# A change to a kernel

A Trainium2 kernel in raw Bass. Each change is traced through the code before it is run; then its result is given, and at the end why.

## The kernel

This version passes the check below. Parts that the changes do not touch are left out, as marked.

~~~python
import concourse.bass as bass
from concourse import mybir
from contextlib import ExitStack
def gnn_kernel(nc, x, src, dst, edge_attr, edge_weight, weight, bias, eps, out):
    fp32, int32, int16 = mybir.dt.float32, mybir.dt.int32, mybir.dt.int16
    ALU, ACT, AX = mybir.AluOpType, mybir.ActivationFunctionType, mybir.AxisListType
    N, D = x.shape
    E = src.shape[0]
    P = 128
    CHUNKS = 8
    SUPER = CHUNKS * P
    WINDOW_BITS = 6
    WINDOW = 1 << WINDOW_BITS
    RING = 4
    ROUNDS = -(-E // (SUPER * RING))
    S = ROUNDS * RING
    FULL, REST = divmod(E, SUPER)
# ... lines 18 to 26 stand in the diff
    LAST_P, LAST_T = divmod(N, T)
    LAST_P16 = LAST_P // 16 * 16
    ACC = NP + WINDOW
    PER_BANK = 512 // D
# ... lines 31 to 50 stand in the diff
        def sb(name, shape, dt=fp32):
            return ctx.enter_context(nc.sbuf_tensor(name, shape, dt))
        edge_w = sb("edge_w", [P, S, CHUNKS])
        edge_ends = sb("edge_ends", [P, S, 2, CHUNKS], int16)
        place = sb("place", [P, DENSE_GROUPS, P, CHUNKS], int32)
        place_w = sb("place_w", [P, DENSE_GROUPS, P, CHUNKS])
        base_row = sb("base_row", [1, S], int32)
        verdict = sb("verdict", [1, 4 * GROUPS])
        sorted_enough = sb("sorted_enough", [1, 1], int32)
        span_max = sb("span_max", [1, 1], int32)
        iota = sb("iota", [P, WINDOW])
        ident = sb("ident", [P, P])
        w_sb = sb("w_sb", [D, D])
        bias_sb = sb("bias_sb", [P, D])
        eps_sb = sb("eps_sb", [P, 1])
        x_sb = sb("x_sb", [Q, T, D])
        h_sb = sb("h_sb", [Q, T, D])
# ... lines 68 to 76 stand in the diff
        banks = [ctx.enter_context(nc.psum_tensor(f"bank{i}", [P, 512], fp32)) for i in range(8)]
        def group_rows(g):
            n = min(P, S - g * P)
            return n, max(0, min(n, FULL - g * P))
        def prepare():
            LONG = SUPER + P
            cut = [0]
            def part(n, dt=fp32, rows=P):
                cut[0] += n
                return arena[0:rows, cut[0] - n:cut[0]].bitcast(dt)
            raw_src, raw_dst = part(SUPER, int32), part(LONG, int32)
            flat_dst, flat_w, flat_src = part(LONG), part(SUPER), part(SUPER)
            line, low, high = part(SUPER, int32), part(SUPER, int32), part(SUPER, int32)
            apart = part(SUPER)
# ... lines 91 to 97 stand in the diff
            raw_loaded, pads_set = sem("raw_loaded"), sem("pads_set")
            flat_ready, dve_step = sem("flat_ready"), sem("dve_step")
            turned_ready, turned_used = sem("turned_ready"), [sem("turned_used0"), sem("turned_used1")]
            ends_turned, ends_used, raw_used = sem("ends_turned"), sem("ends_used"), sem("raw_used")
            x_pad_set, x_loaded, small_loaded = sem("x_pad_set"), sem("x_loaded"), sem("small_loaded")
            with nc.Block() as block:
                @block.gpsimd
                def _(pool):
# ... lines 106 to 108 left out
                    pool.memset(ident[:, :], 0.0).then_inc(pool_step, 1)
                    pool.wait_ge(pool_step, 2)
                    pool.tensor_copy(iota[:, :], iota_int).then_inc(const_ready, 1)
                    pool.affine_select(out=ident[:, :], in_=ident[:, :], compare_op=ALU.not_equal,
                                       fill=1.0, base=0, pattern=[[-1, P]], channel_multiplier=1)\
                        .then_inc(const_ready, 1)
                    pool.memset(acc[:, :], 0.0).then_inc(const_ready, 1)
                @block.sync
                def _(sp):
                    for g in range(GROUPS):
                        n, full = group_rows(g)
                        if full < n:
                            sp.wait_ge(pads_set, 3)
                        elif g > 0:
                            sp.wait_ge(raw_used, g)
                            sp.wait_ge(turned_ready, 6 * g)
                        e0 = g * P * SUPER
                        for a, rows_in in ((dst, raw_dst), (src, raw_src), (edge_weight, flat_w)):
                            if full:
                                sp.dma_start(rows_in[0:full, 0:SUPER], a[e0:e0 + full * SUPER]
                                             .rearrange("(s e) -> s e", e=SUPER)).then_inc(raw_loaded, 16)
                            if full < n and REST:
                                sp.dma_start(rows_in[full:full + 1, 0:REST], a[FULL * SUPER:E]
                                             .rearrange("(s e) -> s e", s=1)).then_inc(raw_loaded, 16)
                        if g < DENSE_GROUPS:
                            sp.dma_start(raw_dst[:, SUPER:LONG], dst[e0 + SUPER:e0 + SUPER + P * SUPER]
                                         .rearrange("(s e) -> s e", e=SUPER)[:, 0:P]).then_inc(raw_loaded, 16)
                @block.scalar
                def _(act):
                    act.dma_start(w_sb[:, :], weight).then_inc(small_loaded, 16)
                    act.dma_start(bias_sb[:, :], bias.rearrange("(a d) -> a d", a=1)
                                  .to_broadcast([P, D])).then_inc(small_loaded, 16)
# ... lines 141 to 148 left out
                    for g in range(GROUPS):
                        n, _full = group_rows(g)
                        s0, s1 = g * P, g * P + n
                        for a, table in enumerate((edge_ends[:, s0:s1, 0, HALF:], edge_w[:, s0:s1, HALF:],
                                                   edge_ends[:, s0:s1, 1, HALF:])):
                            act.wait_ge(turned_ready, 6 * g + 2 * a + 2)
                            act.activation(table, turned[1][:, :, 0:n].rearrange("p j s -> p s j"),
                                           ACT.Copy).then_inc(turned_used[1], 1)
# ... lines 157 to 159 left out
                def _(pe):
                    pe.wait_ge(const_ready, 3)
                    for g in range(GROUPS):
# ... lines 163 to 166 left out
                        for i in range(3):
                            last = pe.transpose(turned_ends[0:1, i, 0:n], ends[0:n, i:i + 1], ident[0:n, 0:n])
                        last.then_inc(ends_turned, 1)
                        for a, flat in enumerate((flat_dst, flat_w, flat_src)):
                            row = flat[0:n, 0:SUPER].rearrange("s (p j) -> s j p", j=CHUNKS)
                            for half in range(2):
                                if 3 * g + a > 0:
                                    pe.wait_ge(turned_used[half], 3 * g + a)
                                for j in range(HALF):
                                    last = pe.transpose(turned[half][:, j, 0:n],
                                                        row[:, HALF * half + j, :], ident[0:n, 0:n])
                                last.then_inc(turned_ready, 1)
                @block.vector
                def _(dve):
                    steps = [0]
                    def step(instruction):
                        steps[0] += 1
                        instruction.then_inc(dve_step, 1)
                        dve.wait_ge(dve_step, steps[0])
                    dve.memset(ends, 0.0)
                    loads = 0
                    for g in range(GROUPS):
# ... lines 189 to 195 left out
                        loads += 3 * ((full > 0) + (full < n and REST > 0)) + (g < DENSE_GROUPS)
                        dve.wait_ge(raw_loaded, 16 * loads)
                        width = LONG if g < DENSE_GROUPS else SUPER
                        step(dve.tensor_copy(flat_src[0:n, :], raw_src[0:n, :]))
                        step(dve.tensor_copy(flat_dst[0:n, 0:width], raw_dst[0:n, 0:width]))
                        if g < DENSE_GROUPS:
                            step(dve.tensor_tensor(apart, flat_dst[:, 1:SUPER + 1], flat_dst[:, 0:SUPER],
                                                   ALU.subtract))
                            step(dve.tensor_reduce(ends[:, 2:3], apart, AX.X, ALU.min))
                            step(dve.scalar_tensor_tensor(apart, flat_dst[:, APART:SUPER + APART], -1.0,
                                                          flat_dst[:, 0:SUPER], ALU.add, ALU.subtract))
                            step(dve.tensor_reduce(ends[:, 3:4], apart, AX.X, ALU.min))
                            step(dve.tensor_tensor(ends[:, 2:3], ends[:, 2:3], ends[:, 3:4], ALU.min))
                        step(dve.tensor_reduce(ends[0:n, 0:1], flat_dst[0:n, 0:SUPER], AX.X, ALU.min))
                        step(dve.tensor_scalar(flat_dst[0:n, 0:SUPER], flat_dst[0:n, 0:SUPER],
                                               ends[0:n, 0:1], None, ALU.subtract))
                        dve.tensor_reduce(ends[0:n, 1:2], flat_dst[0:n, 0:SUPER], AX.X, ALU.max)\
                            .then_inc(flat_ready, 1)
# ... lines 214 to 225 stand in the diff
                            def by_place(table):
                                return table.rearrange("p (q m) -> p q m", q=CHUNKS)
                            step(dve.tensor_tensor(place[:, g, :, :].rearrange("p m q -> p q m"),
                                                   by_place(line), by_place(low), ALU.bitwise_or))
                            step(dve.tensor_copy(place_w[:, g, :, :].rearrange("p m q -> p q m"),
                                                 by_place(flat_w)))
                        dve.sem_inc(raw_used, 1)
# ... lines 233 to 247 left out
                    step(dve.tensor_scalar(verdict[:, 0:1], verdict[:, 0:1], -1.0, WINDOW - 1.0,
                                           ALU.mult, ALU.add))
                    step(dve.tensor_tensor(span_row, span_row, base_float, ALU.add))
                    for g in range(DENSE_GROUPS):
                        of_group = slice(g * P, g * P + P)
                        order, least, most = (verdict[:, 1 + 3 * g + i:2 + 3 * g + i] for i in range(3))
                        step(dve.tensor_reduce(order, order_row[:, of_group], AX.X, ALU.min))
# ... lines 255 to 261 stand in the diff
        stats = sb("stats", [Q, 3, T])
        acc_turned, acc_used, up_step = sem("acc_turned"), sem("acc_used"), sem("up_step")
        centred, squared = sem("centred"), sem("squared")
        var_ready, std_ready = sem("var_ready"), sem("std_ready")
        rows_ready, rows_stored = sem("rows_ready"), sem("rows_stored")
        in_update = [acc_turned, acc_used, up_step, centred, squared, var_ready, std_ready, rows_ready,
                     rows_stored]
        def update(kind, first=False):
# ... lines 270 to 273 left out
            norm = kind != "hop" and kind != "last"
            with nc.Block() as block:
                if not first:
                    @block.tensor
                    def _(pe):
                        right = w_sb[:, :] if kind == "project" else ident[0:D, 0:D]
                        for i, (t0, t1) in enumerate(tiles):
                            if i >= 4:
                                pe.wait_ge(acc_used, i - 3)
                            for t in range(t0, t1):
                                last = pe.matmul(banks[4 + i % 4][0:Q, (t - t0) * D:(t - t0 + 1) * D],
                                                 acc[:, t:t + (Q - 1) * T + 1:T], right,
                                                 start=True, stop=True)
                            last.then_inc(acc_turned, 1)
                if kind != "last":
                    @block.gpsimd
                    def _(pool):
                        pool.tensor_copy(iota_now[:, :], iota[:, :])
                        pool.tensor_copy(base_now[:, :], base_row[:, :])
                        if not first:
                            pool.wait_ge(acc_turned, len(tiles))
                            pool.memset(acc[:, :], 0.0)
                @block.vector
                def _(dve):
                    steps = [0]
                    def step(instruction):
                        steps[0] += 1
                        instruction.then_inc(up_step, 1)
                        dve.wait_ge(up_step, steps[0])
                    if kind == "last":
                        step(dve.tensor_scalar(eps_sb[:, :], eps_sb[:, :], 1.0, None, ALU.add))
                        step(dve.scalar_tensor_tensor(x_sb[:, :, :], h_sb[:, :, :], eps_sb[0:Q, 0:1],
                                                      x_sb[:, :, :], ALU.mult, ALU.add))
                    i = 0
                    for part in range(PARTS):
                        c0, c1 = cuts[part], cuts[part + 1]
                        while not first and i < len(tiles) and tiles[i][0] < c1:
                            t0, t1 = tiles[i]
                            new = banks[4 + i % 4][0:Q, 0:(t1 - t0) * D].rearrange("p (t d) -> p t d", d=D)
                            xs = x_sb[:, t0:t1, :]
                            dve.wait_ge(acc_turned, i + 1)
                            if kind == "project":
                                step(dve.tensor_tensor(scratch[:, t0:t1, :], new, bias_sb[0:Q, :].unsqueeze(1)
                                                       .to_broadcast([Q, t1 - t0, D]), ALU.add))
                                dve.sem_inc(acc_used, 1)
                                step(dve.scalar_tensor_tensor(xs, scratch[:, t0:t1, :], 0.0, xs,
                                                              ALU.max, ALU.add))
                            elif kind == "hop":
                                step(dve.tensor_copy(h_sb[:, t0:t1, :], new))
                                dve.sem_inc(acc_used, 1)
                            else:
                                step(dve.tensor_tensor(xs, new, xs, ALU.add))
                                dve.sem_inc(acc_used, 1)
                            i += 1
                        if norm:
                            xs, hs = x_sb[:, c0:c1, :], h_sb[:, c0:c1, :]
                            total, mean, var = (stats[:, k, c0:c1] for k in range(3))
                            wide = [Q, c1 - c0, D]
                            step(dve.tensor_reduce(total, xs, AX.X, ALU.add))
                            step(dve.tensor_scalar(mean, total, 1.0 / D, None, ALU.mult))
# ... lines 334 to 337 left out
                    if norm:
                        for part in range(PARTS):
                            c0, c1 = cuts[part], cuts[part + 1]
                            _total, _mean, var = (stats[:, k, c0:c1] for k in range(3))
                            dve.wait_ge(squared, part + 1)
                            step(dve.tensor_reduce(var, scratch[:, c0:c1, :], AX.X, ALU.add))
                            dve.tensor_scalar(var, var, 1.0 / D, LN_EPS, ALU.mult, ALU.add).then_inc(var_ready, 1)
                        for part in range(PARTS):
# ... lines 346 to 348 left out
                            dve.wait_ge(std_ready, part + 1)
# ... lines 350 to 353 left out
                if norm:
                    @block.scalar
                    def _(act):
                        for part in range(PARTS):
                            c0, c1 = cuts[part], cuts[part + 1]
                            act.wait_ge(centred, part + 1)
                            act.activation(scratch[:, c0:c1, :], h_sb[:, c0:c1, :], ACT.Square)\
                                .then_inc(squared, 1)
                        for part in range(PARTS):
                            c0, c1 = cuts[part], cuts[part + 1]
                            act.wait_ge(var_ready, part + 1)
# ... lines 365 to 367 left out
                def _(sp):
                    for part in range(PARTS):
                        c0, c1 = cuts[part], cuts[part + 1]
                        sp.wait_ge(rows_ready, part + 1)
                        if kind != "last":
                            sp.dma_start(h_tiles[:, c0:c1, :], h_sb[:, c0:c1, :]).then_inc(rows_stored, 16)
# ... lines 374 to 380 left out
                    sp.wait_ge(rows_stored, 16 * PARTS * (3 if kind == "last" else 1))
            with nc.Block() as block:
                @block.gpsimd
                def _(pool):
                    for signal in in_update:
                        pool.sem_clear(signal)
# ... lines 387 to 389 left out
        SELECTS = 2
        select = sb("select", [P, SELECTS, CHUNKS, WINDOW])
        idx_staged, dst_staged = sem("idx_staged"), sem("dst_staged")
        gathered = [sem(f"gathered{r}") for r in range(RING)]
        selected, multiplied, added = sem("selected"), sem("multiplied"), sem("added")
        features_loaded = [sem(f"features_loaded{r}") for r in range(RING)]
        summed, messages_ready = sem("summed"), sem("messages_ready")
        pad_set, begun, part_loaded = sem("pad_set"), sem("begun"), sem("part_loaded")
        in_round = [idx_staged, dst_staged, *gathered, selected, multiplied, added, *features_loaded,
                    summed, messages_ready, pad_set, begun, part_loaded]
        def stage_edges(act, i, r, first):
            s = bass.ds(i * RING + (first + r), 1)
            act.activation(src_idx[:, r, :], edge_ends[:, s, 1, :].rearrange("p s j -> p (s j)"),
                           ACT.Copy).then_inc(idx_staged, 1)
            act.activation(dst_w[:, r, 0, :], edge_ends[:, s, 0, :].rearrange("p s j -> p (s j)"),
                           ACT.Copy).then_inc(dst_staged, 1)
            act.activation(dst_w[:, r, 1, :], edge_w[:, s, :].rearrange("p s j -> p (s j)"),
                           ACT.Copy).then_inc(dst_staged, 1)
        def stage_next(act, i, r, first):
            act.wait_ge(gathered[r], i * (16 * CHUNKS) + 16 * CHUNKS)
            act.wait_ge(selected, i * RING + (r + 1))
            stage_edges(act, i + 1, r, first)
        def gather(pool, i, r):
            pool.wait_ge(idx_staged, i * RING + (r + 1))
            pool.wait_ge(multiplied, i * RING + (r + 1))
# ... lines 415 to 420 left out
        def select_destinations(dve, i, r, weighted=True):
            dve.wait_ge(dst_staged, i * (2 * RING) + 2 * (r + 1))
            dve.wait_ge(multiplied, i * RING + (RING - SELECTS + r + 1))
            for j in range(CHUNKS):
                last = dve.tensor_scalar(
                    select[:, r % SELECTS, j, :], iota_now[:, :], dst_w[:, r, 0, j:j + 1],
                    dst_w[:, r, 1, j:j + 1] if weighted else None,
                    ALU.is_equal, ALU.mult if weighted else ALU.bypass)
            last.then_inc(selected, 1)
        def multiply(pe, i, r, features_too=False):
            pe.wait_ge(selected, i * RING + (r + 1))
            pe.wait_ge(added, i * RING + (r + 1))
            if features_too:
                pe.wait_ge(messages_ready, i * RING + (r + 1))
            else:
                pe.wait_ge(gathered[r], i * (16 * CHUNKS) + 16 * CHUNKS)
            for j in range(CHUNKS):
                last = pe.matmul(banks[r][0:D, 0:WINDOW], rows[:, r, j, :], select[:, r % SELECTS, j, :],
                                 start=(j == 0), stop=(j == CHUNKS - 1))
            last.then_inc(multiplied, 1)
        def add_window(dve, i, r, first, before=None):
            dve.wait_ge(multiplied, i * RING + (RING + r + 1))
            base = dve.value_load(base_now[0:1, bass.ds(i * RING + (first + r), 1)], min_val=0, max_val=NP)
            window = acc[:, bass.ds(base, WINDOW)]
            dve.wait_ge(added, i * RING + (RING + r))
            if before is not None:
                dve.wait_ge(*before)
            dve.tensor_tensor(window, window, banks[r][0:D, 0:WINDOW], ALU.add).then_inc(added, 1)
        def edge_sum(with_features=False):
            with nc.Fori(0, (widest >> WINDOW_BITS) + 1):
                with nc.Block() as block:
                    @block.gpsimd
                    def _(pool):
                        with pool.Fori(0, ROUNDS) as i:
# ... lines 455 to 460 left out
                    def _(act):
# ... lines 462 to 468 left out
                        with act.Fori(0, ROUNDS - 1) as i:
                            for r in range(RING):
                                message(i, r)
                                stage_next(act, i, r, 0)
# ... lines 473 to 475 left out
                    def _(pe):
                        pe.sem_inc(multiplied, RING)
                        with pe.Fori(0, ROUNDS) as i:
                            for r in range(RING):
                                multiply(pe, i, r, with_features)
                    @block.vector
                    def _(dve):
                        dve.sem_inc(added, RING)
                        with dve.Fori(0, ROUNDS) as i:
                            for r in range(RING + SELECTS - 1):
                                if r < RING:
                                    select_destinations(dve, i, r, not with_features)
                                if r < RING and with_features:
                                    dve.wait_ge(gathered[r], i * (16 * CHUNKS) + 16 * CHUNKS)
                                    dve.wait_ge(features_loaded[r], i * 16 + 16)
                                    dve.tensor_tensor(rows[:, r, :, :], rows[:, r, :, :], features[:, r, :, :],
                                                      ALU.add).then_inc(summed, 1)
                                if r >= SELECTS - 1:
                                    add_window(dve, i, r - (SELECTS - 1), 0)
                    if with_features:
                        @block.sync
                        def _(sp):
                            wide = edge_attr[0:FULL * SUPER, :].rearrange("(s p j) d -> s p j d", p=P, j=CHUNKS)
                            whole = FULL // RING
                            with sp.Fori(0, whole) as i:
                                for r in range(RING):
                                    sp.wait_ge(multiplied, i * RING + (r + 1))
                                    sp.dma_start(features[:, r, :, :], wide[bass.ds(i * RING + r, 1), :, :, :]
                                                 .rearrange("s p j d -> (s p) j d")).then_inc(features_loaded[r], 16)
                            for r in range(RING):
                                slot = features[:, r, :, :]
                                if r < FULL % RING:
                                    sp.wait_ge(multiplied, whole * RING + r + 1)
                                    sp.dma_start(slot, wide[whole * RING + r, :, :, :]).then_inc(features_loaded[r], 16)
                                    continue
                                sp.wait_ge(pad_set, r - FULL % RING + 1)
                                if r == FULL % RING:
                                    e0, e1 = FULL * SUPER, FULL * SUPER + REST_P * CHUNKS
                                    sp.dma_start(slot[0:REST_P, :, :], edge_attr[e0:e1, :]
                                                 .rearrange("(p j) d -> p j d", j=CHUNKS)).then_inc(part_loaded, 16)
                                    sp.dma_start(slot[REST_P:REST_P + 1, 0:REST_J, :], edge_attr[e1:E, :]
                                                 .rearrange("(p j) d -> p j d", p=1)).then_inc(part_loaded, 16)
                                    sp.wait_ge(part_loaded, 32)
                                sp.sem_inc(features_loaded[r], 16)
                with nc.Block() as block:
                    @block.vector
                    def _(dve):
                        dve.tensor_scalar(iota_now[:, :], iota_now[:, :], float(WINDOW), None, ALU.add)
                        dve.tensor_scalar(base_now[:, :], base_now[:, :], float(WINDOW), float(NP),
                                          ALU.add, ALU.min)
                    @block.gpsimd
                    def _(pool):
# ... lines 528 to 580 stand in the diff
            with nc.Block() as block:
                @block.gpsimd
                def _(pool):
                    pool.dma_reset(range(gathered[0].num, gathered[-1].num + 1))
                    if scattered:
                        pool.dma_reset(range(scattered[0].num, scattered[-1].num + 1))
                    for signal in (*in_round, *in_dense, *scattered):
                        pool.sem_clear(signal)
# ... lines 589 to 594 stand in the diff
                    with pool.Fori(0, GATHER_ROUNDS) as i:
                        for r in range(RING):
# ... lines 597 to 666 stand in the diff
        all_places = place[:, :, :, :].rearrange("p g m q -> p (g m q)")
        all_place_w = place_w[:, :, :, :].rearrange("p g m q -> p (g m q)")
        def scatter_step(pool, i2, k, g, first=False):
            pool.wait_ge(place_staged, i2 * (2 * 2) + (2 * k + 2))
            for m in range(STAGE_M):
                for q0 in (0, CHUNKS // 2):
                    if not (first and k == 0 and m == 0):
# ... lines 674 to 676 left out
                    for q in range(q0, q0 + CHUNKS // 2):
                        pool.indirect_dma_start(
                            dense[g][:, :], bass.IndirectOffsetOnAxis(ap=place_now[:, k, m, q:q + 1], axis=0),
                            place_w_now[:, k, m, q:q + 1], None, compute_op=ALU.add,
                        ).then_inc(scattered[q], 16)
        def stage_places(dve, i2, k, first=False):
            if not first:
                for q in range(CHUNKS):
                    dve.wait_ge(scattered[q], i2 * (32 * STAGE_M) + 16 * STAGE_M * (k - 1))
            width = STAGE_M * CHUNKS
            now = bass.ds(i2 * (2 * width) + k * width, width)
            dve.tensor_scalar(place_now[:, k, :, :].rearrange("p m q -> p (m q)"), all_places[:, now], 0,
                              None, ALU.bitwise_or).then_inc(place_staged, 1)
# ... lines 690 to 754 stand in the diff
                            if r < RING:
                                select_destinations(dve, i, r)
                            if r >= SELECTS - 1:
                                add_window(dve, i, r - (SELECTS - 1), FIRST)
                    stage_places(dve, 0, 0, first=True)
                    stage_places(dve, 0, 1, first=True)
# ... lines 761 to 782 stand in the diff
            with nc.Else():
                edge_sum()
        prepare()
        widest = nc.values_load(span_max[0:1, 0:1], min_val=0, max_val=N - 1)
        use_dense = nc.values_load(sorted_enough[0:1, 0:1], min_val=0, max_val=1)
        update("first", first=True)
        weighted_sum(building_sum)
        update("project")
        weighted_sum(dense_sum)
        update("add")
# ... lines 793 to 795 left out
        update("add")
        edge_sum(with_features=True)
        update("last")
# ... lines 799 to 813 left out
~~~

## The check

Each version is built for the chip and then run in the instruction-level simulator with its race detector on. The run must end, and the outputs must be finite and agree with the reference within bounds. A version can fail by a data race, a semaphore race, a deadlock, NaN or inf, wrong values, a read of memory that it has not written, or a refusal by the build. The simulator fills memory that was never written with NaN and refuses most reads of bytes that still belong to an earlier tile. The race detector takes semaphore waits and drains, with what follows from them, as order. Queue order serves between TensorE's matmuls and transposes, except in the row-tile case below; on another engine it does not order a compute instruction's write after an earlier compute instruction's read, whatever the distance. It also counts as data races, when nothing orders them, two engines on one PSUM bank and 32-partition quadrant, reads included; two matmuls from different row tiles of one tiling mode into one bank and quadrant; and two Pool instructions in which different Q7 cores both read or both write the same 16 partitions, the cores being counted from each operand's start partition. A wait on an engine's compute instruction covers its earlier compute instructions. Most reads of SBUF or PSUM bytes last written under another tensor's name are refused, padding included.

## Change 1, to the kernel above

~~~diff
--- before.py
+++ after.py
@@ -18,9 +18,9 @@
     REST_P, REST_J = divmod(REST, CHUNKS)
     GROUPS = -(-S // P)
     HALF = CHUNKS // 2
-    LOW_BITS = 4
+    LOW_BITS = 3
     LOW = 1 << LOW_BITS
-    PIECES = 7
+    PIECES = 14
     T = PIECES * LOW
     Q = -(-N // T)
     NP = Q * T
@@ -31,20 +31,25 @@
     LN_EPS = 1e-5
     NEVER = -1.0e38
     DENSE_GROUPS = 2
-    TILES = 32
+    WIDE_BITS = 8
+    WIDE = 1 << WIDE_BITS
+    TILES = 16
     FIRST_ROUND = DENSE_GROUPS * P // RING
     MIDDLES = [(2 * g + 1) * P * SUPER * N // (2 * E) for g in range(DENSE_GROUPS)]
-    START = [max(0, m - TILES * P // 2) for m in MIDDLES]
+    START = [max(0, m - TILES * WIDE // 2) for m in MIDDLES]
     APART = 127
-    PIECE = P * LOW
-    LINE_BITS = LOW_BITS + 7
+    PIECE = WIDE * LOW
+    SLOTS = 7
+    LINE_BITS = LOW_BITS + WIDE_BITS
     SOURCE_LINES = Q * PIECES
-    assert S // RING - FIRST_ROUND > TILES // 2 and E > DENSE_GROUPS * P * SUPER + APART
+    assert S // RING - FIRST_ROUND > DENSE_GROUPS * TILES and PIECES % SLOTS == 0
+    assert E > DENSE_GROUPS * P * SUPER + APART
+    FILLS = 7
     h_dram = nc.dram_tensor("h_rows", [NP, D], fp32).ap()
     h_tiles = h_dram.rearrange("(p t) d -> p t d", t=T)
     dense = [nc.dram_tensor(f"dense{g}", [TILES * SOURCE_LINES * PIECE, 1], fp32).ap()
              for g in range(DENSE_GROUPS)]
-    dense_whole = [m.rearrange("(t p f) o -> t p (f o)", t=TILES, p=Q) for m in dense]
+    dense_fills = [m.rearrange("(t p a f) o -> t a p (f o)", t=TILES, p=Q, a=FILLS) for m in dense]
     dense_pieces = [m.rearrange("(t p b f) o -> t b p (f o)", t=TILES, p=Q, b=PIECES) for m in dense]
     ctx = ExitStack()
     with ctx:
@@ -68,9 +73,9 @@
         acc = sb("acc", [D, ACC])
         iota_now = sb("iota_now", [P, WINDOW])
         base_now = sb("base_now", [1, S], int32)
-        arena = sb("arena", [P, PIECES * PIECE])
+        arena = sb("arena", [P, SLOTS * PIECE])
         scratch = arena[0:Q, 0:T * D].rearrange("p (t d) -> p t d", d=D)
-        pieces = arena[:, :].rearrange("p (b f) -> p b f", b=PIECES)
+        pieces = arena[:, :].rearrange("p (b f) -> p b f", b=SLOTS)
         features = arena[:, 0:RING * CHUNKS * D].rearrange("p (r j d) -> p r j d", r=RING, j=CHUNKS)
         def sem(name):
             return ctx.enter_context(nc.semaphore(name))
@@ -91,7 +96,7 @@
             iota_int = part(WINDOW, int32)
             base_float, span_row, order_row = part(S, rows=1), part(S, rows=1), part(S, rows=1)
             ends = part(4)
-            assert cut[0] <= PIECES * PIECE
+            assert cut[0] <= SLOTS * PIECE
             turned = [banks[i][:, 0:HALF * P].rearrange("p (j s) -> p j s", j=HALF) for i in range(2)]
             turned_ends = banks[2][:, 0:3 * P].rearrange("p (i s) -> p i s", i=3)
             const_ready, pool_step = sem("const_ready"), sem("pool_step")
@@ -214,12 +219,12 @@
                         if g < DENSE_GROUPS:
                             ints = raw_dst[:, 0:SUPER]
                             step(dve.tensor_scalar(ints, ints, -float(START[g]), None, ALU.add))
-                            step(dve.tensor_scalar(line, ints, 7, None, ALU.logical_shift_right))
+                            step(dve.tensor_scalar(line, ints, WIDE_BITS, None, ALU.logical_shift_right))
                             step(dve.tensor_scalar(high, raw_src, LOW_BITS, None, ALU.logical_shift_right))
                             step(dve.scalar_tensor_tensor(line, line, float(SOURCE_LINES), high,
                                                           ALU.mult, ALU.add))
                             step(dve.tensor_scalar(line, line, LINE_BITS, None, ALU.logical_shift_left))
-                            step(dve.tensor_scalar(high, ints, P - 1, LOW_BITS, ALU.bitwise_and,
+                            step(dve.tensor_scalar(high, ints, WIDE - 1, LOW_BITS, ALU.bitwise_and,
                                                    ALU.logical_shift_left))
                             step(dve.tensor_scalar(low, raw_src, LOW - 1, None, ALU.bitwise_and))
                             step(dve.tensor_tensor(low, low, high, ALU.bitwise_or))
@@ -255,7 +260,7 @@
                         step(dve.tensor_reduce(least, base_float[:, of_group], AX.X, ALU.min))
                         step(dve.tensor_scalar(least, least, -float(START[g]), None, ALU.add))
                         step(dve.tensor_reduce(most, span_row[:, of_group], AX.X, ALU.max))
-                        step(dve.tensor_scalar(most, most, -1.0, START[g] + TILES * P - 1.0,
+                        step(dve.tensor_scalar(most, most, -1.0, START[g] + TILES * WIDE - 1.0,
                                                ALU.mult, ALU.add))
                     step(dve.tensor_reduce(order_row[:, 0:1], verdict[:, :], AX.X, ALU.min))
                     step(dve.tensor_scalar(sorted_enough[:, :], order_row[:, 0:1], 0.0, None, ALU.is_ge))
@@ -528,53 +533,36 @@
                         pool.dma_reset(range(gathered[0].num, gathered[-1].num + 1))
                         for signal in in_round:
                             pool.sem_clear(signal)
-        BLOCK_BANKS = 2
-        block_sum = sb("block_sum", [P, BLOCK_BANKS, D])
-        piece_loaded = [sem(f"piece_loaded{b}") for b in range(PIECES)]
-        piece_used, block_ready = sem("piece_used"), sem("block_ready")
-        block_copied, block_turned, block_added = sem("block_copied"), sem("block_turned"), sem("block_added")
-        in_dense = [*piece_loaded, piece_used, block_ready, block_copied, block_turned, block_added]
-        def load_block(sp, i2, k, source):
+        piece_loaded = [sem(f"piece_loaded{b}") for b in range(SLOTS)]
+        piece_used, block_added = sem("piece_used"), sem("block_added")
+        in_dense = [*piece_loaded, piece_used, block_added]
+        LOADS = PIECES // SLOTS
+        def load_block(sp, u, source):
             for b in range(PIECES):
-                if b < PIECES - 1:
-                    sp.wait_ge(piece_used, i2 * (2 * (PIECES - 1)) + (k * (PIECES - 1) + b + 1))
-                else:
-                    sp.wait_ge(block_ready, i2 * 2 + (k + 1))
-                sp.dma_start(pieces[0:Q, b, :], source[b, :, :]).then_inc(piece_loaded[b], 16)
-        def multiply_block(pe, i2, k, b0, b1):
-            bank = banks[4 + k][:, 0:D]
+                sp.wait_ge(piece_used, u * PIECES + (b + 1))
+                sp.dma_start(pieces[0:Q, b % SLOTS, :], source[b, :, :]).then_inc(piece_loaded[b % SLOTS], 16)
+        def multiply_block(pe, u, b0, b1):
             if b0 == 0:
-                pe.wait_ge(block_copied, i2 * 2 + (k + 1))
+                pe.wait_ge(block_added, u * 2 + 2)
             for b in range(b0, b1):
-                pe.wait_ge(piece_loaded[b], i2 * 32 + (16 * k + 16))
-                piece = pieces[0:Q, b, :].rearrange("p (n l) -> p l n", l=LOW)
+                pe.wait_ge(piece_loaded[b % SLOTS], u * (16 * LOADS) + 16 * (b // SLOTS + 1))
+                piece = pieces[0:Q, b % SLOTS, :].rearrange("p (n l) -> p l n", l=LOW)
                 for l in range(LOW):
-                    last = pe.matmul(bank, piece[:, l, :], h_sb[:, b * LOW + l, :],
-                                     start=(b == 0 and l == 0), stop=(b == PIECES - 1 and l == LOW - 1))
-                    if l == LOW - 1 and b < PIECES - 1:
-                        last.then_inc(piece_used, 1)
-            if b1 == PIECES:
-                last.then_inc(block_ready, 1)
-        def copy_block(act, i2, k):
-            act.wait_ge(block_ready, i2 * 2 + (k + 2))
-            act.wait_ge(block_turned, i2 * 2 + (k + 1))
-            act.activation(block_sum[:, k, :], banks[4 + k][:, 0:D], ACT.Copy).then_inc(block_copied, 1)
-        def turn_block(pe, i2, k):
-            pe.wait_ge(block_copied, i2 * 2 + (k + 3))
-            pe.wait_ge(block_added, i2 * 2 + (k + 1))
-            pe.matmul(banks[6 + k][0:D, 0:P], block_sum[:, k, :], ident[:, :], start=True, stop=True)\
-                .then_inc(block_turned, 1)
-        def add_block(dve, i2, k, column, before):
-            dve.wait_ge(block_turned, i2 * 2 + (k + 3))
-            dve.wait_ge(block_added, i2 * 2 + (k + 2))
+                    half = 64 * (l % 2)
+                    last = pe.matmul(banks[4][half:half + D, 0:WIDE], h_sb[:, b * LOW + l, :], piece[:, l, :],
+                                     start=(b == 0 and l < 2), stop=(b == PIECES - 1 and l >= LOW - 2))
+                last.then_inc(piece_used, 1)
+        def add_block(dve, u, column, before=None):
+            part = acc[:, bass.ds(column, WIDE)]
+            dve.wait_ge(piece_used, u * PIECES + (SLOTS + PIECES))
             if before is not None:
                 dve.wait_ge(*before)
-            part = acc[:, bass.ds(column, P)]
-            dve.tensor_tensor(part, part, banks[6 + k][0:D, 0:P], ALU.add).then_inc(block_added, 1)
+            for half in range(2):
+                dve.wait_ge(block_added, u * 2 + (half + 2))
+                dve.tensor_tensor(part, part, banks[4][64 * half:64 * half + D, 0:WIDE], ALU.add)\
+                    .then_inc(block_added, 1)
         def slots_start_free(engine):
-            for signal, n in {nc.tensor: ((multiplied, RING), (piece_used, PIECES - 1), (block_ready, 1),
-                                          (block_turned, 2)),
-                              nc.scalar: ((block_copied, 2),),
+            for signal, n in {nc.tensor: ((multiplied, RING), (piece_used, SLOTS)),
                               nc.vector: ((added, RING), (block_added, 2))}[engine]:
                 engine.sem_inc(signal, n)
         def clear_dense(scattered=()):
@@ -589,6 +577,7 @@
         GATHER_ROUNDS = ROUNDS - FIRST_ROUND
         FIRST = FIRST_ROUND * RING
         def dense_sum():
+            BLOCKS = DENSE_GROUPS * TILES
             with nc.Block() as block:
                 @block.gpsimd
                 def _(pool):
@@ -597,70 +586,55 @@
                             gather(pool, i, r)
                 @block.sync
                 def _(sp):
-                    with sp.Fori(0, TILES) as i:
-                        for g in range(DENSE_GROUPS):
-                            load_block(sp, i, g, dense_pieces[g][bass.ds(i, 1), :, :, :]
+                    for g in range(DENSE_GROUPS):
+                        with sp.Fori(g * TILES, (g + 1) * TILES) as u:
+                            load_block(sp, u, dense_pieces[g][bass.ds(u - g * TILES, 1), :, :, :]
                                        .rearrange("t b p f -> (t b) p f"))
                 @block.scalar
                 def _(act):
-                    slots_start_free(nc.scalar)
                     for r in range(RING):
                         stage_edges(act, 0, r, FIRST)
-                    with act.Fori(0, TILES) as i:
-                        stage_next(act, i, 0, FIRST)
-                        copy_block(act, i, 0)
-                        stage_next(act, i, 1, FIRST)
-                        stage_next(act, i, 2, FIRST)
-                        copy_block(act, i, 1)
-                        stage_next(act, i, 3, FIRST)
-                    with act.Fori(TILES, GATHER_ROUNDS - 1) as i:
+                    with act.Fori(0, GATHER_ROUNDS - 1) as i:
                         for r in range(RING):
                             stage_next(act, i, r, FIRST)
                 @block.tensor
                 def _(pe):
                     slots_start_free(nc.tensor)
-                    with pe.Fori(0, TILES) as i:
-                        multiply_block(pe, i, 0, 0, 4)
-                        multiply(pe, i, 0)
-                        multiply_block(pe, i, 0, 4, PIECES)
-                        multiply(pe, i, 1)
-                        multiply_block(pe, i, 1, 0, 4)
-                        turn_block(pe, i, 0)
-                        multiply(pe, i, 2)
-                        multiply_block(pe, i, 1, 4, PIECES)
-                        multiply(pe, i, 3)
-                        turn_block(pe, i, 1)
-                    with pe.Fori(TILES, GATHER_ROUNDS) as i:
+                    with pe.Fori(0, BLOCKS) as i:
+                        for r in range(RING):
+                            multiply_block(pe, i, PIECES * r // RING, PIECES * (r + 1) // RING)
+                            multiply(pe, i, r)
+                    with pe.Fori(BLOCKS, GATHER_ROUNDS) as i:
                         for r in range(RING):
                             multiply(pe, i, r)
                 @block.vector
                 def _(dve):
                     slots_start_free(nc.vector)
-                    with dve.Fori(0, TILES) as i:
-                        select_destinations(dve, i, 0)
-                        select_destinations(dve, i, 1)
-                        add_window(dve, i, 0, FIRST, before=(block_added, i * 2 + 2))
-                        select_destinations(dve, i, 2)
-                        add_window(dve, i, 1, FIRST)
-                        add_block(dve, i, 0, i * P + START[0], before=(added, i * RING + (RING + 2)))
-                        select_destinations(dve, i, 3)
-                        add_window(dve, i, 2, FIRST, before=(block_added, i * 2 + 3))
-                        add_window(dve, i, 3, FIRST)
-                        add_block(dve, i, 1, i * P + START[1], before=(added, i * RING + (RING + 4)))
-                    with dve.Fori(TILES, GATHER_ROUNDS) as i:
+                    for g in range(DENSE_GROUPS):
+                        with dve.Fori(g * TILES, (g + 1) * TILES) as i:
+                            select_destinations(dve, i, 0)
+                            select_destinations(dve, i, 1)
+                            add_window(dve, i, 0, FIRST, before=(block_added, i * 2 + 2))
+                            select_destinations(dve, i, 2)
+                            add_window(dve, i, 1, FIRST)
+                            select_destinations(dve, i, 3)
+                            add_window(dve, i, 2, FIRST)
+                            add_block(dve, i, i * WIDE + (START[g] - g * TILES * WIDE),
+                                      before=(added, i * RING + (RING + 3)))
+                            add_window(dve, i, 3, FIRST, before=(block_added, i * 2 + 4))
+                    with dve.Fori(BLOCKS, GATHER_ROUNDS) as i:
                         for r in range(RING + SELECTS - 1):
                             if r < RING:
                                 select_destinations(dve, i, r)
                             if r >= SELECTS - 1:
-                                add_window(dve, i, r - (SELECTS - 1), FIRST,
-                                           before=(block_added, 2 * TILES + 2))
+                                add_window(dve, i, r - (SELECTS - 1), FIRST)
             clear_dense()
         STAGE_M = 4
         STAGES = 2
         place_now = sb("place_now", [P, STAGES, STAGE_M, CHUNKS], int32)
         place_w_now = sb("place_w_now", [P, STAGES, STAGE_M, CHUNKS])
         scattered = [sem(f"scattered{q}") for q in range(CHUNKS)]
-        zero_set, zero_stored = sem("zero_set"), [sem(f"zero_stored{g}") for g in range(DENSE_GROUPS)]
+        zero_set, zero_stored = sem("zero_set"), [sem(f"zero_stored{a}") for a in range(FILLS)]
         place_staged = sem("place_staged")
         in_build = [zero_set, *zero_stored, place_staged]
         STEPS = P // STAGE_M
@@ -690,65 +664,69 @@
             dve.tensor_copy(place_w_now[:, k, :, :].rearrange("p m q -> p (m q)"), all_place_w[:, now])\
                 .then_inc(place_staged, 1)
         def building_sum():
-            HALF_STEPS = STEPS // 2
+            HALF_STEPS = STEPS // STAGES
+            FILL = PIECES * PIECE // FILLS
+            ALL_ZERO = 16 * TILES
+            assert HALF_STEPS == TILES and DENSE_GROUPS == 2
             with nc.Block() as block:
                 @block.gpsimd
                 def _(pool):
                     with pool.Fori(0, GATHER_ROUNDS) as i:
                         for r in range(RING):
                             gather(pool, i, r)
-                    pool.wait_ge(zero_stored[0], 16 * TILES)
+                    for stored in zero_stored:
+                        pool.wait_ge(stored, ALL_ZERO)
                     scatter_step(pool, 0, 0, 0, first=True)
                     scatter_step(pool, 0, 1, 0, first=True)
                     with pool.Fori(1, HALF_STEPS) as i2:
                         for k in range(STAGES):
                             scatter_step(pool, i2, k, 0)
-                    pool.wait_ge(zero_stored[1], 16 * TILES)
+                    for stored in zero_stored:
+                        pool.wait_ge(stored, 2 * ALL_ZERO)
                     with pool.Fori(HALF_STEPS, 2 * HALF_STEPS) as i2:
                         for k in range(STAGES):
                             scatter_step(pool, i2, k, 1)
                 @block.sync
                 def _(sp):
                     sp.wait_ge(zero_set, 1)
+                    def fill(u, target, first=False):
+                        for a in range(FILLS):
+                            if a >= 2:
+                                sp.wait_ge(zero_stored[a - 2], u * 16 + 16)
+                            elif not first:
+                                sp.wait_ge(zero_stored[a - 2], u * 16)
+                            sp.dma_start(target[a, :, :], arena[0:Q, 0:FILL]).then_inc(zero_stored[a], 16)
+                    fill(0, dense_fills[0][0, :, :, :], first=True)
                     for g in range(DENSE_GROUPS):
-                        with sp.Fori(0, TILES) as t:
-                            sp.dma_start(dense_whole[g][bass.ds(t, 1), :, :].rearrange("t p f -> (t p) f"),
-                                         arena[0:Q, :]).then_inc(zero_stored[g], 16)
-                    for g in range(DENSE_GROUPS):
-                        sp.wait_ge(zero_stored[g], 16 * TILES)
+                        with sp.Fori(max(1, g * TILES), (g + 1) * TILES) as u:
+                            fill(u, dense_fills[g][bass.ds(u - g * TILES, 1), :, :, :]
+                                 .rearrange("t a p f -> (t a) p f"))
+                    for stored in zero_stored:
+                        sp.wait_ge(stored, ALL_ZERO * DENSE_GROUPS)
                     for g in range(DENSE_GROUPS):
                         for q in range(CHUNKS):
                             sp.wait_ge(scattered[q], 16 * P * (g + 1))
-                        with sp.Fori(g * TILES // 2, (g + 1) * TILES // 2) as i2:
-                            for k in range(2):
-                                block_k = dense_pieces[g][bass.ds(i2 * 2 + (k - g * TILES), 1), :, :, :]
-                                load_block(sp, i2, k, block_k.rearrange("t b p f -> (t b) p f"))
+                        with sp.Fori(g * TILES, (g + 1) * TILES) as u:
+                            load_block(sp, u, dense_pieces[g][bass.ds(u - g * TILES, 1), :, :, :]
+                                       .rearrange("t b p f -> (t b) p f"))
                 @block.scalar
                 def _(act):
-                    slots_start_free(nc.scalar)
                     for r in range(RING):
                         stage_edges(act, 0, r, FIRST)
                     with act.Fori(0, GATHER_ROUNDS - 1) as i:
                         for r in range(RING):
                             stage_next(act, i, r, FIRST)
-                    with act.Fori(0, TILES) as i2:
-                        for k in range(2):
-                            copy_block(act, i2, k)
                 @block.tensor
                 def _(pe):
                     slots_start_free(nc.tensor)
                     with pe.Fori(0, GATHER_ROUNDS) as i:
                         for r in range(RING):
                             multiply(pe, i, r)
-                    with pe.Fori(0, TILES) as i2:
-                        multiply_block(pe, i2, 0, 0, PIECES)
-                        multiply_block(pe, i2, 1, 0, 4)
-                        turn_block(pe, i2, 0)
-                        multiply_block(pe, i2, 1, 4, PIECES)
-                        turn_block(pe, i2, 1)
+                    with pe.Fori(0, DENSE_GROUPS * TILES) as u:
+                        multiply_block(pe, u, 0, PIECES)
                 @block.vector
                 def _(dve):
-                    dve.memset(arena[0:Q, :], 0.0).then_inc(zero_set, 1)
+                    dve.memset(arena[0:Q, 0:FILL], 0.0).then_inc(zero_set, 1)
                     slots_start_free(nc.vector)
                     with dve.Fori(0, GATHER_ROUNDS) as i:
                         for r in range(RING + SELECTS - 1):
@@ -761,22 +739,18 @@
                     with dve.Fori(1, HALF_STEPS) as i2:
                         for k in range(STAGES):
                             stage_places(dve, i2, k)
-                    with dve.Fori(0, TILES // 2) as i2:
-                        for k in range(2):
-                            stage_places(dve, i2 + HALF_STEPS, k)
-                            add_block(dve, i2, k, i2 * (2 * P) + (START[0] + k * P),
-                                      before=(added, GATHER_ROUNDS * RING + RING))
-                    with dve.Fori(TILES // 2, TILES) as i2:
-                        for k in range(2):
-                            add_block(dve, i2, k, i2 * (2 * P) + (START[1] + k * P - TILES * P),
-                                      before=None)
+                    with dve.Fori(0, TILES) as u:
+                        for k in range(STAGES):
+                            stage_places(dve, u + HALF_STEPS, k)
+                        add_block(dve, u, u * WIDE + START[0], before=(added, GATHER_ROUNDS * RING + RING))
+                    with dve.Fori(TILES, 2 * TILES) as u:
+                        add_block(dve, u, u * WIDE + (START[1] - TILES * WIDE))
             clear_dense(scattered)
             with nc.Block() as block:
                 @block.gpsimd
                 def _(pool):
                     for signal in in_build:
                         pool.sem_clear(signal)
-        assert STEPS == TILES and STAGES == 2
         def weighted_sum(part):
             with nc.If(use_dense):
                 part()
~~~

### Trace

1. Hunks in order.
   - Constants: LOW_BITS 4→3, PIECES 7→14, new WIDE=256, TILES 32→16, SLOTS=7, FILLS=7; START, LINE_BITS and the DRAM views `dense_fills`/`dense_pieces` follow.
   - `arena` and `pieces` are sized by SLOTS.
   - `prepare`: the arena assert, shift WIDE_BITS, mask WIDE-1, verdict bound.
   - Block helpers: `block_sum`, `copy_block`, `turn_block` and the semaphores block_ready/copied/turned go. `multiply_block` now writes banks[4] in two partition halves, and `add_block` reads both.
   - `dense_sum`: new loops on all engines but gpsimd.
   - `building_sum`: zero fills through seven semaphores, new loops, `add_block` per 256 columns.

2. Sizes. T = 14*8 = 112, as 7*16 was. PIECE = 256*8 = 2048, so the arena stays 7*2048*4 = 57344 B. LINE_BITS = 3+8 = 11, unchanged. Each dense tensor holds 16*(Q*14)*2048 elements, equal to 32*(Q*7)*2048. SBUF loses `block_sum` and gains nothing. Semaphores lose three and gain five, and the named lists stay under the 256 on the core, of which some are reserved.

3. Does the address match the matmul's reading? A source node n has n>>3 = p*14+b, because T = 112, and n&7 = l. The address is ((tile*Q*14 + n>>3) << 11) | (((dst-START[g])&255) << 3) | l. `dense_pieces` splits as (t p b f) with f = 2048, and the piece as `"p (n l) -> p l n"` with l=8, so column n is (dst-START[g])&255. The right row is `h_sb[:, b * LOW + l, :]`. The float multiply-add handles line numbers of at most 16*Q*14 ≤ 28672, and the larger address comes only from integer shift and or. The mapping is consistent.

4. Columns. Group g spans START[g] to START[g]+16*256 = +4096, equal to the old 32*128, and the verdict uses TILES*WIDE = 4096. For g=1, i=16: 16*256 + START[1]-4096 = START[1]; i=31 ends at START[1]+4096. Bounds are those of the former reach.

5. Matmul into banks[4]. Output `[half:half + D, 0:WIDE]`: 256 fp32 = 1 KiB, within one bank. Stationary h_sb is [Q,D], moving is [Q,256]. Does the start at l=1 clear the sum of l=0? The Trainium skill's PSUM page gives the zero region as bank × written quadrants. Half 0 covers partitions from 0, half 64 from 64. D must be at most 64: D=128 would make x_sb, h_sb and arena alone 172032 B, and at four row slots, acc, edge tables and places would not fit beside them; the passing version does fit. So `start=(b == 0 and l < 2)` clears each half once. For b=0, l=2 accumulates onto l=0, and l=3 onto l=1. Stops fall on b=13, l=6 and 7. Both halves use the same Q rows, so these are column tiles rather than distinct row tiles, and the tensor-engine page allows a column position of 64.

6. `add_block` operands: acc at partition 0 is the SBUF input, banks[4] at partition 64 the only PSUM input, and the output starts at 0. One PSUM tensor is allowed. The vector page's hang rule and start-partition refusal concern two SBUF inputs; here there is only one. No illegal operand is visible.

7. Piece slots. `piece_used` starts at 7. Load u=0: b=0..6 wait for 1..7 and pass; b=7 waits for 8, which is piece 0 consumed. Block u=1, b=0 waits for 15 = 7+8, piece 7 consumed, the last user of slot 0. u=31, b=13 waits for 448 = 7+441, meaning piece 440 (block 31, b=6) was consumed. Does one `piece_loaded` semaphore have two DMAs in flight? Slot 0 loads b=0 (16) and b=7 (32); the second is issued only after PE consumed the first, and PE waited for 16. PE's thresholds u*32+16 and u*32+32 match.

8. Bank 4 reuse. DVE waits piece_used ≥ 14u+21 = 7+14(u+1): all of block u. PE enters block u when block_added ≥ 2u+2; from the initial 2, u=1 needs 4, both halves of block 0 added. The half waits 2u+2 and 2u+3 serialize the two read-modify-writes of `part`. PE cannot overwrite or collide.

9. `dense_sum`, acc ordering. `added` starts at 4. At i=0, windows 0,1,2 bring it to 7; add_block waits for 7 and raises block_added to 4; window 3 waits for 4. At i=1 window 0 waits added ≥ 8 and block_added ≥ 4. At i=31 window 3 waits 66. The tail drops its `before`: window 0 at i=32 waits added ≥ 132, which includes window 3 of i=31, itself after 66. Transitively ordered.

10. Deadlock there? PE pieces go 0–3, m0, 3–7, m1, 7–10, m2, 10–14, m3. DVE needs m0 for select 2 and window 0, m1 for window 1 and select 3, m2 for window 2, then block i complete, which lies before m3 on PE. Window 3 needs m3, whose selected count was given before add_block. From DVE, PE's next block needs only add_block(i). No cycle. The assertion makes GATHER_ROUNDS exceed 32. Act no longer participates in blocks, and its thresholds per r stay whole.

11. Zero fills. FILL = 14*2048/7 = 4096, the memset covers [0:Q,0:4096], and `(t p a f)` with 7*4096 = 28672 covers each line completely. First trip u=0: a=0,1 are unwaited, a=2 waits zero_stored[0] ≥ 16, a=6 waits [4]. At u=1, a=0 uses index -2, that is [5] ≥ 16, a=1 [6] ≥ 16. Each semaphore has therefore only one DMA in flight: [0] was awaited by a=2 of the former trip. At u=16 the seventeenth DMA on [0] is issued after 256 was seen, so Pool's wait for 256 cannot be met early by group 1. Its second wait is 512 = 32*16. SP waits all seven at 512 before `load_block` overwrites arena, so no fill still reads zeros. The DMA page's warning about two DMAs sharing a semaphore is met by these waits.

12. `building_sum`, stage order. HALF_STEPS = 32/2 = 16 = TILES. DVE at u=0 stages i2=16, k=0,1, waiting scattered ≥ 1984 and 2048, the latter all of group 0; both are reachable without group 1. add_block(0) needs SP, which waits for 2048 and for fills already done. Through u=15 all places to i2=31 are staged, ending at 31*64+32+32 = 2048 elements. SP's later wait for 4096 then follows. PE finishes the gather rounds before blocks, and `before` has added at its final count. Group 1's scatters touch dense[1] while SP reads dense[0].

13. Clearing: `in_dense` lists the remaining semaphores, `in_build` all seven fill semaphores; the last loads and fills are awaited by PE and SP, and clears sit in a later Block. No removed name is still used; `slots_start_free` is called only with tensor and vector.

14. Weighing. No fault was followed to a failure. The riskiest access is DVE's read of banks[4] partitions 64 on, against PE's next block; `pe.wait_ge(block_added, u * 2 + 2)` with the piece_used wait closes it. Remaining doubt lies in whether the build accepts `u - g * TILES` and the two column halves. The forecast is a pass.

Verdict before the run: it passes the check (chance of passing: 84 in 100).

### Result

The version passed the check.

## Why change 1 passed

A near version failed with a semaphore race:

~~~text
SemaphoreRace: SP (I-1607) waits for semaphore $145 zero_stored0 >= 16, which can be met by SP (I-1604) (incremented it to 16) and also by SP (I-1605) (incremented it to 32): on hardware the wait may pass after either.
~~~

From that version to this one:

~~~diff
--- before.py
+++ after.py
@@ -635,5 +635,5 @@
         place_w_now = sb("place_w_now", [P, STAGES, STAGE_M, CHUNKS])
         scattered = [sem(f"scattered{q}") for q in range(CHUNKS)]
-        zero_set, zero_stored = sem("zero_set"), [sem(f"zero_stored{g}") for g in range(DENSE_GROUPS)]
+        zero_set, zero_stored = sem("zero_set"), [sem(f"zero_stored{a}") for a in range(FILLS)]
         place_staged = sem("place_staged")
         in_build = [zero_set, *zero_stored, place_staged]
@@ -667,5 +667,5 @@
             HALF_STEPS = STEPS // STAGES
             FILL = PIECES * PIECE // FILLS
-            ALL_ZERO = 16 * FILLS * TILES
+            ALL_ZERO = 16 * TILES
             assert HALF_STEPS == TILES and DENSE_GROUPS == 2
             with nc.Block() as block:
@@ -675,5 +675,6 @@
                         for r in range(RING):
                             gather(pool, i, r)
-                    pool.wait_ge(zero_stored[0], ALL_ZERO)
+                    for stored in zero_stored:
+                        pool.wait_ge(stored, ALL_ZERO)
                     scatter_step(pool, 0, 0, 0, first=True)
                     scatter_step(pool, 0, 1, 0, first=True)
@@ -681,5 +682,6 @@
                         for k in range(STAGES):
                             scatter_step(pool, i2, k, 0)
-                    pool.wait_ge(zero_stored[1], ALL_ZERO)
+                    for stored in zero_stored:
+                        pool.wait_ge(stored, 2 * ALL_ZERO)
                     with pool.Fori(HALF_STEPS, 2 * HALF_STEPS) as i2:
                         for k in range(STAGES):
@@ -688,19 +690,18 @@
                 def _(sp):
                     sp.wait_ge(zero_set, 1)
+                    def fill(u, target, first=False):
+                        for a in range(FILLS):
+                            if a >= 2:
+                                sp.wait_ge(zero_stored[a - 2], u * 16 + 16)
+                            elif not first:
+                                sp.wait_ge(zero_stored[a - 2], u * 16)
+                            sp.dma_start(target[a, :, :], arena[0:Q, 0:FILL]).then_inc(zero_stored[a], 16)
+                    fill(0, dense_fills[0][0, :, :, :], first=True)
                     for g in range(DENSE_GROUPS):
-                        def fill(t, blocks):
-                            for a in range(FILLS):
-                                if not (blocks is None and a < 2):
-                                    sp.wait_ge(zero_stored[g], t * (16 * FILLS) + 16 * (a - 1)
-                                               if blocks is not None else 16 * (a - 1))
-                                sp.dma_start(dense_fills[g][t if blocks is None else blocks, a, :, :]
-                                             if blocks is None else dense_fills[g][blocks, a, :, :]
-                                             .rearrange("t p f -> (t p) f"),
-                                             arena[0:Q, 0:FILL]).then_inc(zero_stored[g], 16)
-                        fill(0, None)
-                        with sp.Fori(1, TILES) as t:
-                            fill(t, bass.ds(t, 1))
-                    for g in range(DENSE_GROUPS):
-                        sp.wait_ge(zero_stored[g], ALL_ZERO)
+                        with sp.Fori(max(1, g * TILES), (g + 1) * TILES) as u:
+                            fill(u, dense_fills[g][bass.ds(u - g * TILES, 1), :, :, :]
+                                 .rearrange("t a p f -> (t a) p f"))
+                    for stored in zero_stored:
+                        sp.wait_ge(stored, ALL_ZERO * DENSE_GROUPS)
                     for g in range(DENSE_GROUPS):
                         for q in range(CHUNKS):
~~~

The easiest place to break was the zero fill, where SP keeps two DMAs in flight. The near version put both on one semaphore. It issued a=0 and a=1 on `zero_stored[g]`, then waited for `16 * (a - 1)`, which is 16 at a=2. The message shows that wait (I-1607) open to I-1604 or I-1605, so it names neither transfer. This rule comes from the message; the Trainium skill's DMA page warns likewise that two DMAs in flight on one semaphore mix their engine completions.

Here each position a has its own semaphore. `sp.wait_ge(zero_stored[a - 2], u * 16 + 16)` names one transfer. At u=1, a=0 the index wraps to `zero_stored[5]` with threshold 16. Every semaphore's previous DMA has been awaited before its next is issued. Its count reaches 256 after group 0 and 512 after group 1, the values for which Pool waits on all seven. SP waits for 512 on all seven before `load_block` overwrites `arena`.

In the near version the early waits only paced SP: the source stayed zero, and `ALL_ZERO` there counted every fill of a group. Harm on a chip is therefore unlikely (not run).

The block path holds separately: `pe.wait_ge(block_added, u * 2 + 2)` keeps PE out of bank 4 until both halves are added.

The trace in hindsight. The forecast was right. Step 11 decided it: it asked whether two DMAs share a semaphore and closed that with the wrapped index, 16 at u=1, 256 for group 0 and 512 = 32*16. Steps 7 to 10 and 12 recount correctly: 448 = 7+441, 66, 132, and 1984, 2048 and 4096.



Step 5's bound of D at 64 is a guess from space, since the value of D and part of the allocations are not printed. The result settles for this build that `u - g * TILES` and outputs at partitions 0 and 64 of bank 4 are accepted. It settles nothing about a chip.

To carry over. When a DMA loop keeps several transfers in flight, check that each increment which an intermediate wait does not count is ordered after that wait or after the increments it counts, and follow any wrapped index across the loop's trips, including where one group's loop hands over to the next.
